# A change to a kernel

A Trainium2 kernel in raw Bass. Each change is traced through the code before it is run; then its result is given, and at the end why.

## The inputs

The reference program's inputs, by name, type and shape:

~~~text
x: float32 [32, 64, 256]
ctx_512: float32 [32, 1601, 128]
L0_xattn_Wq: float32 [256, 256]
L0_xattn_bq: float32 [256]
L0_xattn_Wk: float32 [128, 256]
L0_xattn_bk: float32 [256]
L0_xattn_Wv: float32 [128, 256]
L0_xattn_bv: float32 [256]
L0_xattn_Wo: float32 [256, 256]
L0_xattn_bo: float32 [256]
L0_attn_w_qkv: float32 [256, 768]
L0_ffn_gate_w: float32 [8, 256]
L0_ffn_rms_w: float32 [256]
L0_ffn_W1: float32 [8, 704, 256]
L0_ffn_W2: float32 [8, 704, 256]
L0_ffn_W3: float32 [8, 256, 704]
L1_xattn_Wq: float32 [256, 256]
L1_xattn_Wkv: float32 [512, 128]
L1_xattn_Wo: float32 [256, 256]
L1_attn_W_in: float32 [1024, 256]
L1_attn_W_out: float32 [256, 512]
L1_attn_conv_w_fwd: float32 [512, 4]
L1_attn_conv_b_fwd: float32 [512]
L1_attn_Wx_fwd: float32 [96, 512]
L1_attn_Wdt_fwd: float32 [512, 64]
L1_attn_bdt_fwd: float32 [512]
L1_attn_A_log_fwd: float32 [512, 16]
L1_attn_D_fwd: float32 [512]
L1_attn_conv_w_rev: float32 [512, 4]
L1_attn_conv_b_rev: float32 [512]
L1_attn_Wx_rev: float32 [96, 512]
L1_attn_Wdt_rev: float32 [512, 64]
L1_attn_bdt_rev: float32 [512]
L1_attn_A_log_rev: float32 [512, 16]
L1_attn_D_rev: float32 [512]
L1_ffn_wi_w: float32 [1024, 256]
L1_ffn_wo_w: float32 [256, 1024]
L1_ffn_lora_As: float32 [8, 16, 256]
L1_ffn_lora_Bs: float32 [8, 1024, 16]
L1_ffn_top_k_indices: int32 [2]
L1_ffn_top_k_values: float32 [2]
~~~

## The kernel

This version passes the check below. Parts that the changes do not touch are left out, as marked.

~~~python
import concourse.bass as bass
from concourse import mybir
from concourse.alu_op_type import AluOpType as ALU
from contextlib import ExitStack
F32 = mybir.dt.float32
F32R = mybir.dt.float32r
U32 = mybir.dt.uint32
I32 = mybir.dt.int32
ACT = mybir.ActivationFunctionType
AX = mybir.AxisListType
ds = bass.ds
P = 128
B, LQ, D = 32, 64, 256
LKV, DC = 1601, 128
H, DH = 16, 16
TOK = B * LQ
NT = TOK // P
KD = D // P
NB = 512
NBLK = TOK // NB
TPB = NB // P
# ... lines 22 to 25 left out
NE, DE = 8, 704
# ... lines 27 to 33 left out
DI, NS, KC, R = 512, 16, 4, 64
CI = DI // P
# ... lines 36 to 39 left out
    def sb(name, shape, dt=F32):
        return ctx.enter_context(nc.sbuf_tensor(name, shape, dt))
    def ps(name, shape, dt=F32):
        return ctx.enter_context(nc.psum_tensor(name, shape, dt))
    def sem(name):
        s = ctx.enter_context(nc.semaphore(name))
        sem.taken.append(s)
        return s
    sem.taken = []
# ... lines 49 to 61 left out
def layer_norm(nc, tag, x_sb, xnT, ident, rms=None, rows=None, loads=None):
    UT = 4
    with ExitStack() as ctx:
        sb, ps, sem = alloc(nc, ctx)
# ... lines 66 to 178 left out
    sb, ps, sem = alloc(nc, ctx)
# ... lines 180 to 199 left out
        for n, (c, blk) in enumerate(parts):
# ... lines 201 to 209 left out
        for n, (c, blk) in enumerate(parts):
# ... lines 211 to 213 left out
def cross_attention(nc, tag, x_sb, ident, x_sel, pair_mask, ctxT, wq, wk, wv, wo, bq, bv, bo):
# ... lines 215 to 254 left out
    ORDER = PROLOGUE + [op for s in range(STEPS) for op in step_ops(s)] + [("P", STEPS - 1), ("S", B - 1), ("W", B // 2 - 1)]
    AT = {op: n for n, op in enumerate(ORDER)}
    READS = {"act": 0, "dve": 0}
    READ = []
# ... lines 259 to 262 left out
    with ExitStack() as ctx:
        sb, ps, sem = alloc(nc, ctx)
# ... lines 265 to 334 left out
        bias = sb(f"{tag}_bias", [P, D])
# ... lines 336 to 338 left out
        const_done = sem(f"{tag}_const_done")
# ... lines 340 to 343 left out
        act_free = sem(f"{tag}_act_free")
        dve_free = sem(f"{tag}_dve_free")
        max_done = sem(f"{tag}_max_done")
        score_ready = [sem(f"{tag}_score_ready{ph}") for ph in range(2)]
        exp_done = sem(f"{tag}_exp_done")
# ... lines 349 to 352 left out
        def bank(op):
            return misc_ps[:, AT[op] % NMB, :]
        def last_maximum(b, n):
            return max((("M", b, n, j) for j in range(QUADS)), key=lambda op: AT[op])
        def made(e, op):
            e.wait_ge(misc_ready, AT[op] + 1)
        def read_out(e, op):
            reader, n = READ[AT[op]]
            e.wait_ge(act_free if reader == "act" else dve_free, n)
# ... lines 362 to 369 left out
        def _(pe):
            def open_bank(op):
                if AT[op] >= NMB:
                    read_out(pe, ORDER[AT[op] - NMB])
                return bank(op)
# ... lines 375 to 418 left out
            def spread_sums(op):
                b = op[1]
                dst = open_bank(op)
# ... lines 422 to 424 left out
            def project_out(op):
                dst = open_bank(op)
# ... lines 427 to 431 left out
            def weigh(op):
                s = op[1]
                g = s % NG
                dst = open_bank(op)
# ... lines 436 to 438 left out
                for h, i in enumerate(mine):
                    for r in range(GROUPS):
                        c, half = r // 2, r % 2
# ... lines 442 to 448 left out
            def scores(s):
# ... lines 450 to 463 left out
                def score(n, strips):
                    h, c = parts[n]
                    for j in strips:
                        rows = slice(j * 32, (j + 1) * 32)
# ... lines 468 to 526 left out
        def _(act):
# ... lines 528 to 536 left out
            def keep_values(op):
                g = op[1] % NG
                rows, n = slice(0, keys(tiles(g)[0])), len(tiles(g))
# ... lines 540 to 550 left out
            for s in range(STEPS):
                u, g = divmod(s, NG)
                rows, n = slice(0, keys(tiles(g)[0])), len(tiles(g)) * 2 * P
# ... lines 554 to 606 left out
        def _(dve):
# ... lines 608 to 626 left out
            HALF = GROUPS * LQ // 2
            def invert(op, half):
                read_out(dve, op)
                of = slice(half * HALF, (half + 1) * HALF)
# ... lines 631 to 639 left out
            def gather(op):
                b, g = divmod(op[1], NG)
                total = u_sb[:, b % 2, :, :].rearrange("p r q -> p (r q)")
                made(dve, op)
                if g == 0:
                    nc.vector.tensor_copy(total, bank(op)[:, 0:GROUPS * LQ]).then_inc(dve_free, 1)
                else:
                    read_out(dve, ("P", op[1] - 1))
                    nc.vector.tensor_tensor(total, bank(op)[:, 0:GROUPS * LQ], total, ALU.add).then_inc(dve_free, 1)
# ... lines 649 to 686 left out
def self_attention(nc, x_sb, ident, a):
    QUADS = 4
    HEAD_PAIRS = D // (2 * DH)
    HALF = HEAD_PAIRS // 2
    VB = 3
    with ExitStack() as ctx:
        sb, ps, sem = alloc(nc, ctx)
# ... lines 694 to 733 left out
        x_done = sem("s_x_done")
        block = open_block(nc, ctx, sem)
        FOLDS = 3
        def tokens(t):
            return slice(t * P, (t + 1) * P)
# ... lines 739 to 745 left out
        def _(pool):
            def add_up(t):
                pool.wait_ge(probs_done, t + 1)
                if t > 0:
                    pool.wait_ge(sums_done, t)
                w = probs[:, t % 2, :, :, :].rearrange("p n s k -> p (n s) k")
                nc.gpsimd.tensor_tensor(folded[:, :, 0:32], w[:, :, 0:32], w[:, :, 32:64], ALU.add).then_inc(fold_done, 1)
                pool.wait_ge(fold_done, FOLDS * t + 1)
                nc.gpsimd.tensor_tensor(folded[:, :, 0:16], folded[:, :, 0:16], folded[:, :, 16:32], ALU.add
                                        ).then_inc(fold_done, 1)
                pool.wait_ge(fold_done, FOLDS * t + 2)
                nc.gpsimd.tensor_tensor(folded[:, :, 0:8], folded[:, :, 0:8], folded[:, :, 8:16], ALU.add
                                        ).then_inc(fold_done, 1)
# ... lines 759 to 770 left out
        def _(pe):
            def project(t):
                if t > 0:
                    pe.wait_ge(kept, t)
                for c in range(2 * KD):
                    for k in range(KD):
                        ins = nc.tensor.matmul(qk_ps[:, c, :], w_sb[:, k, c * P:(c + 1) * P], xnT[:, k, tokens(t)],
                                               start=k == 0, stop=k == KD - 1)
                ins.then_inc(qk_done, 1)
                if t > 0:
                    pe.wait_ge(v_done, t)
                for k in range(KD):
                    ins = nc.tensor.matmul(value_ps[:, 0:D], xnT[:, k, tokens(t)], w_sb[:, k, 2 * D:3 * D],
                                           start=k == 0, stop=k == KD - 1)
                ins.then_inc(value_done, 1)
            def scores(t):
# ... lines 787 to 789 left out
                for c in range(KD):
                    for s in range(2):
                        for j in range(QUADS):
                            rows = slice(j * 32, (j + 1) * 32)
# ... lines 794 to 798 left out
            def turn(t):
                pe.wait_ge(probs_done, t + 1)
                for half in range(2):
                    if t + half > 0:
                        pe.wait_ge(pT_done, 2 * t + half)
                    for i in range(HALF):
                        ins = nc.tensor.transpose(
                            pT_ps[:, i, :], probs[:, t % 2, half * HALF + i, :, :].rearrange("p s k -> p (s k)"),
                            ident[:, :])
                    ins.then_inc(trans_done, 1)
# ... lines 809 to 834 left out
        def _(act):
            def keep(t):
# ... lines 837 to 839 left out
                for h in range(2):
                    nc.scalar.activation(qz[:, t % 2, :, h, :],
                                         qk_ps[:, 0:KD, :].rearrange("p c (s q) -> p (c s) q", q=LQ), ACT.Copy,
                                         scale=mask[:, h:h + 1])
# ... lines 844 to 876 left out
        def _(dve):
# ... lines 878 to 889 left out
            def divide(t):
# ... lines 891 to 901 left out
                for s in range(2):
                    for h in range(2):
                        own = rows_of(h)
# ... lines 905 to 918 left out
        sb, ps, sem = alloc(nc, ctx)
# ... lines 920 to 940 left out
        sb, ps, inner_sem = alloc(nc, ctx)
# ... lines 942 to 969 left out
def route(nc, ctx, x_sb, ident, a, w1, w2, w3, rms_w, prob, slot, block_expert, slot_rows,
          rms_in, w_in, zeroed, zero_out, scattered):
    sb, ps, sem = alloc(nc, ctx)
    xnT = normed(nc, ctx, "m")
    rows = sb("m_rows", [P, NT, D])
# ... lines 975 to 1006 left out
    first = sb("m_first", [P, NT, NE])
# ... lines 1008 to 1014 left out
    before = sb("m_before", [P, NE, NT])
# ... lines 1016 to 1119 left out
def expert_blocks(nc, ctx, ident, w1, w2, w3, rms_w, block_expert, slot_rows, slot_out, w_in, scattered, stored):
    sb, ps, sem = alloc(nc, ctx)
    HN = DE // 2
    rows = sb("m_block_rows", [P, 2, D])
    yT = sb("m_yT", [P, 2, KD, P])
    gate = sb("m_gate", [P, 2, HN])
# ... lines 1126 to 1134 left out
    rows_turned = sem("m_rows_turned")
# ... lines 1136 to 1142 left out
    out_done = sem("m_out_done")
# ... lines 1144 to 1147 left out
    def steps(engine, step):
# ... lines 1149 to 1158 left out
    def _(sp):
# ... lines 1160 to 1162 left out
        def step(pair, j, b):
            n = pair * 2 + j
            if exists(b, 2):
                sp.wait_ge(rows_turned, n + 1)
                load(pair * 2 + 2, j)
            sp.wait_ge(out_done, n + 1)
            sp.dma_start(slot_out.rearrange("(b p) d -> b p d", p=P)[ds(n, 1), :, :].rearrange("b p d -> p (b d)"),
                         out[:, j, :]).then_inc(stored[j], 16)
# ... lines 1171 to 1174 left out
    def _(pe):
        def turn_rows(pair, j):
            n = pair * 2 + j
            pe.wait_ge(rows_in[j], pair * 16 + 16)
            pe.wait_ge(yT_done, n)
            for c in range(KD):
                ins = nc.tensor.transpose(yT_ps[:, c * P:(c + 1) * P], rows[:, j, c * P:(c + 1) * P], ident[:, :])
            ins.then_inc(rows_turned, 1)
# ... lines 1183 to 1195 left out
        def step(pair, j, b):
            n = pair * 2 + j
            pe.wait_ge(h_done, n + 1)
            pe.wait_ge(hT_done, n * 2)
            for c in range(EC):
                m = ELAST if c == EC - 1 else P
                ins = nc.tensor.transpose(hT_ps[0:m, c // CB, c % CB * P:(c % CB + 1) * P],
                                          h[:, :, :].rearrange("p a n -> p (a n)")[:, c * P:c * P + m], ident[:, :])
                if c in (CB - 1, EC - 1):
                    ins.then_inc(h_turned, 1)
            if exists(b, 1):
                products(pair + (1 if j else 0), 1 - j)
            if exists(b, 2):
                turn_rows(pair + 1, j)
            e = pe.value_load(block_expert[0:1, ds(n, 1)], min_val=0, max_val=NE - 1)
            pe.wait_ge(hT_done, n * 2 + 2)
            pe.wait_ge(out_done, n)
            for c in range(EC):
                m = ELAST if c == EC - 1 else P
                ins = nc.tensor.matmul(out_ps[:, 0:D], hT[0:m, c, :],
                                       w3[0:m, ds(e, 1), c, :].rearrange("p e n -> p (e n)"),
                                       start=c == 0, stop=c == EC - 1)
            ins.then_inc(out_made, 1)
# ... lines 1219 to 1224 left out
    def _(act):
        def take_rows(n, j):
            act.wait_ge(rows_turned, n + 1)
# ... lines 1228 to 1230 left out
        def silu(n):
            act.wait_ge(up_done, n + 1)
            act.wait_ge(h_done, n)
            nc.scalar.activation(gate[:, :, :], up_ps[:, :, 0:HN], ACT.Silu).then_inc(gate_done, 1)
        def step(pair, j, b):
            n = pair * 2 + j
            act.wait_ge(h_turned, n * 2 + 1)
            act.wait_ge(out_made, n)
            nc.scalar.activation(hT[:, 0:CB, :].rearrange("p c n -> p (c n)"), hT_ps[:, 0, :], ACT.Copy
                                 ).then_inc(hT_done, 1)
            if exists(b, 1):
                silu(n + 1)
            if exists(b, 2):
                take_rows(n + 2, j)
# ... lines 1245 to 1247 left out
        steps(act, step)
    @block.vector
    def _(dve):
        def hidden(n):
            dve.wait_ge(gate_done, n + 1)
            dve.wait_ge(h_turned, n * 2)
            nc.vector.tensor_tensor(h[:, :, :], mul_ps[:, :, 0:HN], gate[:, :, :], ALU.mult).then_inc(h_done, 1)
        def step(pair, j, b):
            n = pair * 2 + j
            dve.wait_ge(h_turned, n * 2 + 2)
            dve.wait_ge(out_made, n)
            nc.vector.tensor_copy(hT[:, CB, :], hT_ps[:, 1, 0:P])
            nc.vector.tensor_copy(hT[0:ELAST, CB + 1, :], hT_ps[0:ELAST, 1, P:2 * P]).then_inc(hT_done, 1)
            if exists(b, 1):
                hidden(n + 1)
            dve.wait_ge(out_made, n + 1)
            if b is None or b > 1:
                dve.wait_ge(stored[j], pair * 16)
            nc.vector.tensor_copy(out[:, j, :], out_ps[:, 0:D]).then_inc(out_done, 1)
        hidden(0)
        steps(dve, step)
def mamba(nc, x_sb, ident, a):
    with ExitStack() as ctx:
        sb, _, outer_sem = alloc(nc, ctx)
# ... lines 1272 to 1289 stand in the diff
    with ExitStack() as ctx:
# ... lines 1291 to 1296 stand in the diff
            sp.dma_start(win[:, :, :], a["b_win"]).then_inc(w_in, 16)
            sp.dma_start(wout[:, :, :], a["b_wout"]).then_inc(dir_in, 16)
            for d, tag in enumerate("fr"):
                sp.dma_start(wx[:, d, :, :], a[f"b{tag}_wx"]).then_inc(dir_in, 16)
                sp.dma_start(wdt[:, d, :], a[f"b{tag}_wdt"]).then_inc(dir_in, 16)
                sp.dma_start(vecs[:, d, :, :], a[f"b{tag}_vecs"]).then_inc(dir_in, 16)
                sp.dma_start(a_log[:, d, :, :], a[f"b{tag}_a_log"]).then_inc(dir_in, 16)
        layer_norm(nc, "ln_b", x_sb, xnT, ident, loads=loads)
        x_ps = ps("b_x_ps", [P, 2, NB])
        z_ps = ps("b_z_ps", [P, 2, NB])
        dbl_ps = ps("b_dbl_ps", [ROWS, 2, NB])
        zeroed = sem("b_zeroed")
        x_done = sem("b_x_done")
# ... lines 1310 to 1319 left out
        def _(sp):
            with sp.Fori(0, NBLK) as blk:
                for d in range(2):
                    tokens = ds(blk * NB, NB)
                    sp.wait_ge(rows_done, blk * 2 + d + 3)
                    sp.dma_start(b_rows[d, :, tokens], xdbl[R:R + NS, d, tokens]).then_inc(rows_out, 16)
            sp.wait_ge(rows_out, NBLK * 2 * 16)
        @block.tensor
        def _(pe):
            pe.wait_ge(w_in, 16)
            pe.wait_ge(dir_in, 16 * DIR_LOADS)
# ... lines 1331 to 1356 left out
        def _(act):
            act.wait_ge(zeroed, 1)
            def silu(blk, c):
                for d in range(2):
                    act.wait_ge(conv_step, blk * (CI * 2 * KC) + (c * 2 * KC + 2 * (KC - 1) + d + 1))
                    t = xc[:, d, c, ds(blk * NB, NB)]
                    nc.scalar.activation(t, t, ACT.Silu).then_inc(xc_done, 1)
            def take_rows(blk):
                for d in range(2):
                    act.wait_ge(dbl_done, blk * 2 + d + 1)
                    nc.scalar.activation(xdbl[:, d, ds(blk * NB, NB)], dbl_ps[:, d, :], ACT.Copy).then_inc(rows_done, 1)
            def input_block(blk, first=False):
                for c in range(CI):
                    act.wait_ge(x_done, blk * CI + (c + 1))
                    if not first or c > 1:
                        act.wait_ge(conv_step, blk * (CI * 2 * KC) + (c - 1) * 2 * KC)
# ... lines 1373 to 1375 left out
                    nc.scalar.activation(zs[:, c, ds(blk * NB, NB)], z_ps[:, c % 2, :], ACT.Silu).then_inc(z_moved, 1)
                    if c > 0:
                        silu(blk, c - 1)
                    elif not first:
                        silu(blk - 1, CI - 1)
                    if c == CI - 1 and not first:
                        take_rows(blk - 1)
            input_block(0, first=True)
            with act.Fori(1, NBLK) as blk:
                input_block(blk)
            silu(NBLK - 1, CI - 1)
            take_rows(NBLK - 1)
        @block.vector
        def _(dve):
            nc.vector.memset(xpad[:, :, :, 0:KC - 1], 0.0)
            nc.vector.memset(xpad[:, :, :, KC - 1 + LQ:], 0.0).then_inc(zeroed, 1)
            def convolve(blk, c):
                dve.wait_ge(x_moved, blk * CI + (c + 3))
                for tap in range(KC):
                    for d in range(2):
                        out = by_sequence(xc[:, d, c, ds(blk * NB, NB)])
                        off = KC - 1 - tap + KC - 1 if d else tap
                        window = xpad[:, c % 2, :, off:off + LQ]
                        if tap == 0:
                            ins = nc.vector.tensor_scalar(out, window, vecs[:, d, c, 0:1], vecs[:, d, c, KC:KC + 1],
                                                          ALU.mult, ALU.add)
                        else:
                            dve.wait_ge(conv_step, blk * (CI * 2 * KC) + (c * 2 * KC + 2 * (tap - 1) + d + 1))
                            ins = nc.vector.scalar_tensor_tensor(out, window, vecs[:, d, c, tap:tap + 1], out,
                                                                 ALU.mult, ALU.add)
                        ins.then_inc(conv_step, 1)
            dve.wait_ge(dir_in, 16 * DIR_LOADS)
            for c in range(CI):
                convolve(0, c)
            with dve.Fori(1, NBLK) as blk:
                for c in range(CI):
                    convolve(blk, c)
# ... lines 1413 to 1431 stand in the diff
    decay_ps = ps("b_decay_ps", [P, 2, NB])
    a_done = sem("b_a_done")
# ... lines 1434 to 1458 stand in the diff
        return p // NBLK, p % NBLK
    def inside(p):
# ... lines 1461 to 1615 stand in the diff
            for c in range(CI):
                ins = nc.vector.tensor_scalar(diag[:, d, c, :], ident[:, :], vecs[:, d, c, KC + 2:KC + 3], None, ALU.mult)
# ... lines 1618 to 1686 stand in the diff
        sb, ps, sem = alloc(nc, ctx)
        xnT = normed(nc, ctx, "f")
        wi = sb("f_wi", [P, KD, FF])
        wo = sb("f_wo", [P, CF, D])
        wk = sb("f_wk", [P, TOPK, KD, FF])
        lora_a = sb("f_lora_a", [RANK, TOPK, D])
        lora_b = sb("f_lora_b", [RANK, TOPK, FF])
        index = sb("f_index", [1, TOPK], I32)
        value = sb("f_value", [P, TOPK])
        i_in = sem("f_i_in")
        w_in = sem("f_w_in")
        lora_in = sem("f_lora_in")
        def loads(sp):
            sp.dma_start(index[:, :], a["f_index"]).then_inc(i_in, 16)
# ... lines 1701 to 1704 left out
            for k in range(TOPK):
                e = sp.value_load(index[0:1, k:k + 1], min_val=0, max_val=NE - 1)
# ... lines 1707 to 1710 left out
        layer_norm(nc, "ln_f", x_sb, xnT, ident, loads=loads)
# ... lines 1712 to 1724 left out
        out_ps = ps("f_out_ps", [P, TPB, NB])
# ... lines 1726 to 1740 left out
        x_done = sem("f_x_done")
# ... lines 1742 to 1744 left out
        def part(blk):
            return slice(blk * NB, (blk + 1) * NB)
        @block.tensor
        def _(pe):
# ... lines 1749 to 1757 left out
            with pe.Fori(0, NBLK) as blk:
# ... lines 1759 to 1770 left out
                pe.wait_ge(x_done, blk * TPB + TPB)
                for c in range(CF):
                    pe.wait_ge(h_lo_done, blk * CF + c + 3)
                    for i in range(TPB):
                        rows = slice(i * P, (i + 1) * P)
# ... lines 1776 to 1780 left out
        def _(act):
            def split_x(blk):
                nc.scalar.activation(x_hi[:, :, part(blk)], xnT[:, :, part(blk)], ACT.Copy).then_inc(x_hi_done, 1)
            split_x(0)
            for n, (k, c, cols) in enumerate(LORA):
                act.wait_ge(wk_done, n + 1)
                nc.scalar.activation(wk_hi[:, k, c, cols], wk[:, k, c, cols], ACT.Copy).then_inc(wk_hi_done, 1)
            act.wait_ge(w_in, 48)
            nc.scalar.activation(wo_hi[:, :, :], wo[:, :, :], ACT.Copy).then_inc(wo_hi_done, 1)
            for blk in range(1, NBLK):
                split_x(blk)
            def split_h(blk, c):
                act.wait_ge(h_done, blk * CF + c + 3)
                act.wait_ge(h_used, blk * CF + c + 1)
                nc.scalar.activation(h_hi[:, c, :], h[:, c % 2, :], ACT.Copy).then_inc(h_hi_done, 1)
# ... lines 1796 to 1804 left out
        def _(dve):
            def split_x(blk):
                dve.wait_ge(x_hi_done, blk + 1)
                nc.vector.tensor_tensor(x_lo[:, :, part(blk)], xnT[:, :, part(blk)], x_hi[:, :, part(blk)].bitcast(F32),
                                        ALU.subtract).then_inc(x_lo_done, 1)
# ... lines 1810 to 1832 left out
            with dve.Fori(0, NBLK) as blk:
# ... lines 1834 to 1847 left out
                for i in range(TPB):
                    x_t = x_sb[:, ds(blk * TPB + i, 1), :].rearrange("p a d -> p (a d)")
                    nc.vector.tensor_tensor(x_t, out_ps[:, i, 0:D], x_t, ALU.add).then_inc(x_done, 1)
def program(nc, a, out):
    with ExitStack() as ctx:
        sb, ps, sem = alloc(nc, ctx)
        x_sb = sb("x", [P, NT, D])
        ident = sb("ident", [P, P])
# ... lines 1856 to 1947 left out
~~~

## The check

Each version is built for the chip and then run in the instruction-level simulator with its race detector on. The run must end, and the outputs must be finite and agree with the reference within bounds. A version can fail by a data race, a semaphore race, a deadlock, NaN or inf, wrong values, a read of memory that it has not written, or a refusal by the build. The simulator fills memory that was never written with NaN and refuses most reads of bytes that still belong to an earlier tile.

## Change 1, to the kernel above

~~~diff
--- before.py
+++ after.py
@@ -1272,18 +1272,17 @@
         zs = sb("b_zs", [P, CI, TOK])
         xc = sb("b_xc", [P, 2, CI, TOK])
         xdbl = sb("b_xdbl", [R + 2 * NS, 2, TOK])
-        wx = sb("b_wx", [P, 2, CI, R + 2 * NS])
         wdt = sb("b_wdt", [R, 2, DI])
         wout = sb("b_wout", [P, CI, D])
         vecs = sb("b_vecs", [P, 2, CI, KC + 3])
         a_log = sb("b_a_log", [P, 2, CI, NS])
         b_rows = nc.dram_tensor("b_b_rows", (2, NS, TOK), F32, kind="Internal").ap()
         dir_in = outer_sem("b_dir_in")
-        project(nc, x_sb, ident, a, zs, xc, xdbl, wx, wdt, wout, vecs, a_log, b_rows, dir_in)
+        project(nc, x_sb, ident, a, zs, xc, xdbl, wdt, wout, vecs, a_log, b_rows, dir_in)
         recur(nc, ctx, outer_sem, x_sb, ident, zs, xc, xdbl, wdt, wout, vecs, a_log, b_rows)
 def by_sequence(ap):
     return ap.rearrange("p (s l) -> p s l", l=LQ)
-def project(nc, x_sb, ident, a, zs, xc, xdbl, wx, wdt, wout, vecs, a_log, b_rows, dir_in):
+def project(nc, x_sb, ident, a, zs, xc, xdbl, wdt, wout, vecs, a_log, b_rows, dir_in):
     SEQ = NB // LQ
     DIR_LOADS = 9
     ROWS = R + 2 * NS
@@ -1291,6 +1290,7 @@
         sb, ps, sem = alloc(nc, ctx)
         xnT = normed(nc, ctx, "b")
         win = sb("b_win", [P, KD, 2 * DI])
+        wx = sb("b_wx", [P, 2, CI, R + 2 * NS])
         xpad = sb("b_xpad", [P, 2, SEQ, PADL])
         w_in = sem("b_win_in")
         def loads(sp):
@@ -1413,19 +1413,22 @@
 def recur(nc, ctx, outer_sem, x_sb, ident, zs, xc, xdbl, wdt, wout, vecs, a_log, b_rows):
     sb, ps, sem = alloc(nc, ctx)
     PASSES = 2 * NBLK
-    TPH = TPB // 2
-    BY_ACT = TPB - 1
-    PARTS = NS * BY_ACT + 1
-    a_neg = sb("b_a_neg", [P, 2, CI, NS])
+    STATES = PASSES * NS
+    FIRST = 2
+    CAP = 80.0
+    TURNED = (1, 0, 3, 2)
+    READ = (0, 3, 2)
+    SUMMED = 1
+    OH = D // 2
+    a_neg = a_log
     diag = sb("b_diag", [P, 2, CI, P])
-    table = sb("b_table", [P, 1])
-    dt = sb("b_dt", [P, CI, NB])
+    dt = sb("b_dt", [P, 2, CI, NB])
     dtx = sb("b_dtx", [P, CI, NB])
     b_all = sb("b_b_all", [P, 2, NB])
     c_turned = sb("b_c_turned", [P, 2, NT, NS])
-    drive = sb("b_drive", [P, 2, CI, NB])
+    drive = sb("b_drive", [P, 3, 2, NB])
     state = sb("b_state", [P, 2, CI, NB])
-    read = sb("b_read", [P, BY_ACT, DI])
+    read = sb("b_read", [P, len(READ), DI])
     total = sb("b_total", [P, DI])
     acc_ps = ps("b_acc_ps", [P, CI, NB])
     turn_ps = ps("b_turn_ps", [P, 2, NB])
@@ -1434,25 +1437,22 @@
     const_done = sem("b_const_done")
     b_in = [sem(f"b_b_in{j}") for j in range(2)]
     step_done = sem("b_step_done")
-    abs_done = sem("b_abs_done")
+    raw_done = sem("b_raw_done")
+    cap_done = sem("b_cap_done")
+    excess_done = sem("b_excess_done")
     exp_done = sem("b_exp_done")
-    soft_done = sem("b_soft_done")
-    relu_done = sem("b_relu_done")
+    log_done = sem("b_log_done")
     dt_done = sem("b_dt_done")
     dtx_done = sem("b_dtx_done")
-    rows_turned = sem("b_rows_turned")
-    c_done = sem("b_c_done")
     edge_done = sem("b_edge_done")
     decay_done = sem("b_decay_done")
     drive_done = sem("b_drive_done")
     state_done = sem("b_state_done")
     turn_done = sem("b_turn_done")
-    read_done = sem("b_read_done")
-    total_done = sem("b_total_done")
+    act_free = sem("b_act_free")
+    dve_free = sem("b_dve_free")
     acc_done = sem("b_acc_done")
     y_done = sem("b_y_done")
-    out_done = sem("b_out_done")
-    x_done = sem("b_x_done")
     sem.taken.extend(outer_sem.taken)
     block = open_block(nc, ctx, sem)
     def direction(p):
@@ -1461,155 +1461,269 @@
         return slice(0, LQ - 1) if direction(p)[0] else slice(1, LQ)
     def tokens(p):
         return slice(direction(p)[1] * NB, (direction(p)[1] + 1) * NB)
-    def c_of(p, n, i):
+    def scratch(q):
+        return state[:, q, :, :] if q < FIRST else xc[:, 0, :, 0:NB]
+    def extra(k):
+        p, n = divmod(k, NS)
+        if n == 0 or n >= NS - 3:
+            return ("skip", 0 if n == 0 else n - (NS - 4))
+        if p == 0:
+            return None
+        steps, outs = ((1, 2, 11, 12), 3) if p == 1 else ((1, 2, 3, 4), 5)
+        if n in steps:
+            return ("step", p + 1, steps.index(n)) if p + 1 < PASSES else None
+        if outs <= n < outs + 2 * TPB:
+            return ("out", p - 1) + divmod(n - outs, 2)
+        return None
+    def softplus_at(p):
+        return ((13, 14), (13, 14), (14, 14, 15, 15), 15, (15, 15)) if p == 1 else ((5, 6), (7, 8), (8, 9, 10, 11), 12, (14, 14))
+    USES = [("rows", d) for d in range(2)]
+    for k in range(STATES):
+        USES += [("tile", k, i) for i in TURNED]
+        if extra(k) is not None and extra(k)[0] != "skip":
+            USES.append(extra(k))
+    USES += [("out", PASSES - 1, i, h) for i in range(TPB) for h in range(2)]
+    AT = {use: n for n, use in enumerate(USES)}
+    READS = {"act": 0, "dve": 0}
+    READ_AT = {}
+    for use in USES:
+        by = "dve" if use[0] == "out" or use[0] == "tile" and use[2] == SUMMED else "act"
+        READS[by] += 1
+        READ_AT[use] = (by, READS[by])
+    SUMS = []
+    for k in range(STATES):
+        if k > 0:
+            SUMS.append(("read", k - 1, 2))
+        if k > 0 and k % NS == 0:
+            SUMS.append(("total", k // NS - 1))
+        SUMS += [("read", k, 0), ("read", k, 1)]
+    SUMS += [("read", STATES - 1, 2), ("total", PASSES - 1)]
+    SUM_AT = {s: n + 1 for n, s in enumerate(SUMS)}
+    def bank(use):
+        return turn_ps[:, AT[use] % 2, :]
+    def made(e, use):
+        e.wait_ge(turn_done, AT[use] + 1)
+    def read_out(e, use):
+        by, n = READ_AT[use]
+        e.wait_ge(act_free if by == "act" else dve_free, n)
+    def c_of(k, i):
+        p, n = divmod(k, NS)
         d, blk = direction(p)
         return c_turned[:, d, blk * TPB + i, n:n + 1]
-    STATES = [(p, n) for p in range(PASSES) for n in range(NS)]
     @block.sync
     def _(sp):
-        for k, (p, n) in enumerate(STATES):
+        for k in range(STATES):
+            p, n = divmod(k, NS)
             if k >= 2:
-                sp.wait_ge(drive_done, (k - 1) * CI)
+                sp.wait_ge(drive_done, (k - 1) * 2)
             sp.dma_start(b_all[:, k % 2, :], b_rows[direction(p)[0], n:n + 1, tokens(p)].rearrange("n t -> (n t)")
                          .partition_broadcast(P)).then_inc(b_in[k % 2], 16)
     @block.tensor
     def _(pe):
-        pe.wait_ge(const_done, 1)
+        def open_bank(use):
+            if AT[use] >= 2:
+                read_out(pe, USES[AT[use] - 2])
+            return bank(use)
+        def step(q, c, dst):
+            d = direction(q)[0]
+            return nc.tensor.matmul(dst, wdt[:, d, c * P:(c + 1) * P], xdbl[0:R, d, tokens(q)], start=True, stop=True)
         def turn_rows():
             own = slice(R, R + 2 * NS)
             for d in range(2):
+                dst = open_bank(("rows", d))
                 for t in range(NT):
-                    ins = nc.tensor.transpose(turn_ps[:, d, t * 2 * NS:(t + 1) * 2 * NS], xdbl[own, d, t * P:(t + 1) * P],
+                    ins = nc.tensor.transpose(dst[:, t * 2 * NS:(t + 1) * 2 * NS], xdbl[own, d, t * P:(t + 1) * P],
                                               ident[own, own])
-            ins.then_inc(rows_turned, 1)
+                ins.then_inc(turn_done, 1)
         def turn(k, i):
-            if i == 0:
-                pe.wait_ge(state_done, (k + 1) * CI)
-            if i >= 2:
-                pe.wait_ge(read_done, k * BY_ACT + i - 1)
-            elif k > 0 and i == 0:
-                pe.wait_ge(read_done, k * BY_ACT)
-            elif k > 0:
-                pe.wait_ge(total_done, k)
+            dst = open_bank(("tile", k, i))
             for c in range(CI):
-                ins = nc.tensor.transpose(turn_ps[:, i % 2, c * P:(c + 1) * P], state[:, k % 2, c, i * P:(i + 1) * P],
-                                          ident[:, :])
+                ins = nc.tensor.transpose(dst[:, c * P:(c + 1) * P], state[:, k % 2, c, i * P:(i + 1) * P], ident[:, :])
             ins.then_inc(turn_done, 1)
-        def add_up(i, part):
+        def add_up(i, part, first=False):
             for c in range(CI):
                 ins = nc.tensor.matmul(acc_ps[:, c, i * P:(i + 1) * P], part[:, c * P:(c + 1) * P], ident[:, :],
-                                       start=False, stop=True, skip_group_check=True)
+                                       start=first, stop=True, skip_group_check=True)
             ins.then_inc(acc_done, 1)
-        def gather(k, i):
-            pe.wait_ge(read_done, k * BY_ACT + i + 1)
-            add_up(i, read[:, i, :])
-        def output(p):
+        def gather(k, r):
+            p, n = divmod(k, NS)
+            if n == 0 and r == 0:
+                if p > 0:
+                    pe.wait_ge(y_done, p * CI)
+                else:
+                    pe.wait_ge(raw_done, FIRST * CI)
+            read_out(pe, ("tile", k, READ[r]))
+            add_up(READ[r], read[:, r, :], first=n == 0 and r == 0)
+        def add_total(p):
+            read_out(pe, ("tile", (p + 1) * NS - 1, SUMMED))
+            add_up(SUMMED, total)
+        def output(use):
+            _, p, i, h = use
             d, blk = direction(p)
-            for i in range(TPB):
-                for c in range(CI):
-                    t = blk * TPB + i
-                    ins = nc.tensor.matmul(turn_ps[:, i // TPH, i % TPH * D:(i % TPH + 1) * D],
-                                           xc[:, d, c, t * P:(t + 1) * P], wout[:, c, :], start=c == 0, stop=c == CI - 1)
-                if i % TPH == TPH - 1:
-                    ins.then_inc(out_done, 1)
-        for p in range(PASSES):
-            d, blk = direction(p)
+            t = blk * TPB + i
+            dst = open_bank(use)
+            pe.wait_ge(y_done, (p + 1) * CI)
             for c in range(CI):
-                if p > 0:
-                    pe.wait_ge(y_done, (p - 1) * CI + c + 1)
-                nc.tensor.matmul(acc_ps[:, c, :], wdt[:, d, c * P:(c + 1) * P], xdbl[0:R, d, tokens(p)],
-                                 start=True, stop=True).then_inc(step_done, 1)
-            if p > 0:
-                output(p - 1)
+                ins = nc.tensor.matmul(dst[:, 0:OH], xc[:, d, c, t * P:(t + 1) * P], wout[:, c, h * OH:(h + 1) * OH],
+                                       start=c == 0, stop=c == CI - 1)
+            ins.then_inc(turn_done, 1)
+        def besides(k):
+            use = extra(k)
+            p = k // NS
+            if use is None:
+                return
+            if use[0] == "skip":
+                c = use[1]
+                nc.tensor.matmul(acc_ps[:, c, :], diag[:, direction(p)[0], c, :], xc[:, direction(p)[0], c, tokens(p)],
+                                 start=False, stop=True, skip_group_check=True)
+            elif use[0] == "step":
+                step(use[1], use[2], open_bank(use)).then_inc(turn_done, 1)
             else:
-                turn_rows()
+                output(use)
+        pe.wait_ge(const_done, 1)
+        for q in range(FIRST):
             for c in range(CI):
-                pe.wait_ge(relu_done, p * CI + c + 1)
-                nc.tensor.matmul(acc_ps[:, c, :], diag[:, d, c, :], xc[:, d, c, tokens(p)], start=True, stop=True)
-            if p > 0:
-                pe.wait_ge(x_done, p * 2)
-            else:
-                pe.wait_ge(c_done, 1)
-            for n in range(NS):
-                k = p * NS + n
-                turn(k, 0)
-                turn(k, 1)
-                if n > 0:
-                    gather(k - 1, 2)
-                turn(k, 2)
-                gather(k, 0)
-                turn(k, 3)
-                gather(k, 1)
-            gather((p + 1) * NS - 1, 2)
-            pe.wait_ge(total_done, (p + 1) * NS)
-            add_up(BY_ACT, total)
-        pe.wait_ge(y_done, PASSES * CI)
-        output(PASSES - 1)
+                if q > 0:
+                    pe.wait_ge(raw_done, c + 1)
+                step(q, c, acc_ps[:, c, :]).then_inc(step_done, 1)
+        turn_rows()
+        for k in range(STATES):
+            pe.wait_ge(state_done, (k + 1) * CI)
+            turn(k, 1)
+            turn(k, 0)
+            if k > 0:
+                gather(k - 1, 2)
+            if k > 0 and k % NS == 0:
+                add_total(k // NS - 1)
+            turn(k, 3)
+            turn(k, 2)
+            gather(k, 0)
+            besides(k)
+            gather(k, 1)
+        gather(STATES - 1, 2)
+        add_total(PASSES - 1)
+        for i in range(TPB):
+            for h in range(2):
+                output(("out", PASSES - 1, i, h))
     @block.scalar
     def _(act):
-        def make_decay(p, n, c):
-            q = (p * NS + n) * CI + c
+        def make_decay(k, c):
+            p, n = divmod(k, NS)
+            q = k * CI + c
             if n == 0:
                 act.wait_ge(dt_done, p * CI + c + 1)
+            if n == 0 and direction(p)[1] == 0 and c < 2:
+                act.wait_ge(edge_done, direction(p)[0] * 2 + c + 1)
             if q >= 2:
                 act.wait_ge(state_done, q - 1)
             nc.scalar.activation(by_sequence(decay_ps[:, c % 2, :])[:, :, inside(p)],
-                                 by_sequence(dt[:, c, :])[:, :, inside(p)], ACT.Exp,
+                                 by_sequence(dt[:, p % 2, c, :])[:, :, inside(p)], ACT.Exp,
                                  scale=a_neg[:, direction(p)[0], c, n:n + 1]).then_inc(decay_done, 1)
-        def read_tile(p, n, i):
-            k = p * NS + n
-            act.wait_ge(turn_done, k * TPB + i + 1)
+        def read_tile(k, r):
+            use = ("tile", k, READ[r])
+            made(act, use)
             if k > 0:
-                act.wait_ge(acc_done, p * PARTS + (n - 1) * BY_ACT + i + 1 if n > 0 else p * PARTS)
-            nc.scalar.activation(read[:, i, :], turn_ps[:, i % 2, :], ACT.Copy, scale=c_of(p, n, i)).then_inc(read_done, 1)
-        nc.scalar.activation(a_neg[:, :, :, :], a_log[:, :, :, :], ACT.Exp).then_inc(a_done, 1)
-        for p in range(PASSES):
-            d, blk = direction(p)
-            if p > 0:
-                act.wait_ge(drive_done, p * NS * CI)
-            bias = vecs[:, d, :, KC + 1:KC + 2]
+                act.wait_ge(acc_done, SUM_AT["read", k - 1, r])
+            nc.scalar.activation(read[:, r, :], bank(use), ACT.Copy, scale=c_of(k, READ[r])).then_inc(act_free, 1)
+        def keep_step(q, c, src):
+            return nc.scalar.activation(dt[:, q % 2, c, :], src, ACT.Identity, bias=vecs[:, direction(q)[0], c, KC + 1:KC + 2])
+        def exponential(q, c):
+            act.wait_ge(excess_done, q * CI + c + 1)
+            nc.scalar.activation(scratch(q)[:, c, :], scratch(q)[:, c, :], ACT.Exp).then_inc(exp_done, 1)
+        def logarithm(q, c):
+            act.wait_ge(exp_done, q * CI + c + 1)
+            nc.scalar.activation(scratch(q)[:, c, :], scratch(q)[:, c, :], ACT.Ln, bias=1.0).then_inc(log_done, 1)
+        def besides(k):
+            use = extra(k - 1) if k > 0 else None
+            if use is not None and use[0] == "step":
+                made(act, use)
+                keep_step(use[1], use[2], bank(use)).then_inc(act_free, 1)
+            p, n = divmod(k, NS)
+            if p > 0 and p + 1 < PASSES:
+                _, _, exps, logs, _ = softplus_at(p)
+                for c in range(CI):
+                    if exps[c] == n:
+                        exponential(p + 1, c)
+                if logs == n:
+                    for c in range(CI):
+                        logarithm(p + 1, c)
+        nc.scalar.activation(a_neg[:, :, :, :], a_neg[:, :, :, :], ACT.Exp).then_inc(a_done, 1)
+        for q in range(FIRST):
             for c in range(CI):
-                act.wait_ge(step_done, p * CI + c + 1)
-                nc.scalar.activation(dtx[:, c, :], acc_ps[:, c, :], ACT.Abs, bias=bias[:, c, :]).then_inc(abs_done, 1)
+                act.wait_ge(step_done, q * CI + c + 1)
+                keep_step(q, c, acc_ps[:, c, :]).then_inc(raw_done, 1)
+        for q in range(FIRST):
             for c in range(CI):
-                act.wait_ge(abs_done, p * CI + c + 1)
-                nc.scalar.activation(dtx[:, c, :], dtx[:, c, :], ACT.Exp, scale=-1.0).then_inc(exp_done, 1)
+                exponential(q, c)
+        for d in range(2):
+            made(act, ("rows", d))
+            nc.scalar.activation(c_turned[:, d, :, :], bank(("rows", d)).rearrange("p (t r) -> p t r", r=2 * NS)[:, :, NS:],
+                                 ACT.Copy).then_inc(act_free, 1)
+        for q in range(FIRST):
             for c in range(CI):
-                act.wait_ge(exp_done, p * CI + c + 1)
-                nc.scalar.activation(dtx[:, c, :], dtx[:, c, :], ACT.Ln, bias=1.0).then_inc(soft_done, 1)
-            if p == 0:
-                act.wait_ge(a_done, 2)
-            nc.scalar.activation(table[:, :], a_neg[:, 0, 0, 0:1], ACT.Exp)
-            act.wait_ge(edge_done, d + 1)
-            if p == 0:
-                act.wait_ge(rows_turned, 1)
-                nc.scalar.activation(c_turned[:, :, :, :],
-                                     turn_ps[:, :, :].rearrange("p d (t r) -> p d t r", r=2 * NS)[:, :, :, NS:], ACT.Copy
-                                     ).then_inc(c_done, 1)
-                act.wait_ge(c_done, 1)
-            for n in range(NS):
-                k = p * NS + n
-                for c in range(CI):
-                    make_decay(p, n, c)
-                    if n > 0 and c > 0:
-                        read_tile(p, n - 1, c - 1)
-            for i in range(BY_ACT):
-                read_tile(p, NS - 1, i)
+                logarithm(q, c)
+        act.wait_ge(a_done, 2)
+        act.wait_ge(act_free, 2)
+        for c in range(2):
+            make_decay(0, c)
+        for k in range(STATES):
+            if k > 0:
+                read_tile(k - 1, 0)
+            make_decay(k, 2)
+            if k > 0:
+                read_tile(k - 1, 1)
+            make_decay(k, 3)
+            if k > 0:
+                read_tile(k - 1, 2)
+            if k + 1 < STATES:
+                make_decay(k + 1, 0)
+            besides(k)
+            if k + 1 < STATES:
+                make_decay(k + 1, 1)
+        for r in range(len(READ)):
+            read_tile(STATES - 1, r)
     @block.gpsimd
     def _(pool):
-        def make_drive(k, c):
-            if k > 1:
-                pool.wait_ge(state_done, (k - 2) * CI + c + 2)
-            nc.gpsimd.tensor_tensor(drive[:, k % 2, c:c + 2, :], b_all[:, k % 2:k % 2 + 1, :].broadcast_to([P, 2, NB]),
-                                    dtx[:, c:c + 2, :], ALU.mult).then_inc(drive_done, 2)
-        for p in range(PASSES):
-            for n in range(NS):
-                k = p * NS + n
-                pool.wait_ge(b_in[k % 2], k // 2 * 16 + 16)
-                if n == 0:
-                    pool.wait_ge(dtx_done, p * CI + CI)
-                for c in range(0, CI, 2):
-                    make_drive(k, c)
+        def make_drive(k, half):
+            p, n = divmod(k, NS)
+            h = 2 * k + half
+            if n == 0:
+                pool.wait_ge(dtx_done, p * CI + half * 2 + 2)
+            if h >= 3:
+                pool.wait_ge(state_done, (h - 2) * 2)
+            nc.gpsimd.tensor_tensor(drive[:, h % 3, :, :], b_all[:, k % 2:k % 2 + 1, :].broadcast_to([P, 2, NB]),
+                                    dtx[:, half * 2:half * 2 + 2, :], ALU.mult).then_inc(drive_done, 1)
+        def cap(q, half):
+            read_out(pool, ("step", q, half * 2 + 1))
+            if q == FIRST:
+                pool.wait_ge(turn_done, AT["out", 0, TPB - 1, 1] + 1)
+            of = slice(half * 2, half * 2 + 2)
+            nc.gpsimd.tensor_scalar(scratch(q)[:, of, :], dt[:, q % 2, of, :], CAP, None, ALU.min).then_inc(cap_done, 2)
+        def excess(q, half):
+            pool.wait_ge(cap_done, q * CI + half * 2 + 2)
+            of = slice(half * 2, half * 2 + 2)
+            nc.gpsimd.tensor_tensor(dt[:, q % 2, of, :], dt[:, q % 2, of, :], scratch(q)[:, of, :], ALU.subtract
+                                    ).then_inc(excess_done, 2)
+        def join(q, half):
+            pool.wait_ge(excess_done, q * CI + half * 2 + 2)
+            pool.wait_ge(log_done, q * CI + half * 2 + 2)
+            of = slice(half * 2, half * 2 + 2)
+            nc.gpsimd.tensor_tensor(dt[:, q % 2, of, :], dt[:, q % 2, of, :], scratch(q)[:, of, :], ALU.add
+                                    ).then_inc(dt_done, 2)
+        for k in range(STATES):
+            p, n = divmod(k, NS)
+            pool.wait_ge(b_in[k % 2], k // 2 * 16 + 16)
+            for half in range(2):
+                make_drive(k, half)
+            if p > 0 and p + 1 < PASSES:
+                caps, excesses, _, _, joins = softplus_at(p)
+                for half in range(2):
+                    if caps[half] == n:
+                        cap(p + 1, half)
+                    if excesses[half] == n:
+                        excess(p + 1, half)
+                    if joins[half] == n:
+                        join(p + 1, half)
     @block.vector
     def _(dve):
         for d in range(2):
@@ -1618,69 +1732,91 @@
         ins.then_inc(const_done, 1)
         dve.wait_ge(a_done, 1)
         nc.vector.tensor_scalar(a_neg[:, :, :, :], a_neg[:, :, :, :], -1.0, None, ALU.mult).then_inc(a_done, 1)
-        def scan(p, n, c):
-            k = p * NS + n
-            dve.wait_ge(drive_done, k * CI + c // 2 * 2 + 2)
+        def clear_edge(d, j):
+            edge = slice(LQ - 1, LQ) if d else slice(0, 1)
+            nc.vector.memset(by_sequence(decay_ps[:, j, :])[:, :, edge], 0.0).then_inc(edge_done, 1)
+        def scan(k, c):
+            p = k // NS
+            h = 2 * k + c // 2
+            dve.wait_ge(drive_done, h + 1)
             dve.wait_ge(decay_done, k * CI + c + 1)
             if k > 1:
-                dve.wait_ge(turn_done, (k - 1) * TPB)
+                dve.wait_ge(turn_done, AT["tile", k - 2, TURNED[-1]] + 1)
             def order(ap):
                 return ap[:, ::-1] if direction(p)[0] else ap
-            nc.vector.tensor_tensor_scan(order(state[:, k % 2, c, :]), order(decay_ps[:, c % 2, :]), order(drive[:, k % 2, c, :]),
-                                         0.0, ALU.mult, ALU.add).then_inc(state_done, 1)
-        def sum_tile(p, n):
-            k = p * NS + n
-            tile = turn_ps[:, BY_ACT % 2, :]
+            nc.vector.tensor_tensor_scan(order(state[:, k % 2, c, :]), order(decay_ps[:, c % 2, :]),
+                                         order(drive[:, h % 3, c % 2, :]), 0.0, ALU.mult, ALU.add).then_inc(state_done, 1)
+        def sum_tile(k):
+            p, n = divmod(k, NS)
+            use = ("tile", k, SUMMED)
             if k == 0:
-                dve.wait_ge(c_done, 1)
-            dve.wait_ge(turn_done, (k + 1) * TPB)
+                dve.wait_ge(act_free, 2)
+            made(dve, use)
             if n == 0:
                 if p > 0:
-                    dve.wait_ge(acc_done, p * PARTS)
-                ins = nc.vector.tensor_scalar(total[:, :], tile, c_of(p, n, BY_ACT), None, ALU.mult)
+                    dve.wait_ge(acc_done, SUM_AT["total", p - 1])
+                ins = nc.vector.tensor_scalar(total[:, :], bank(use), c_of(k, SUMMED), None, ALU.mult)
             else:
-                dve.wait_ge(total_done, k)
-                ins = nc.vector.scalar_tensor_tensor(total[:, :], tile, c_of(p, n, BY_ACT), total[:, :], ALU.mult, ALU.add)
-            ins.then_inc(total_done, 1)
-        def add_output(p):
-            for i in range(2):
-                dve.wait_ge(out_done, p * 2 + i + 1)
-                t = direction(p)[1] * TPB + i * TPH
-                x_t = x_sb[:, t:t + TPH, :].rearrange("p a d -> p (a d)")
-                nc.vector.tensor_tensor(x_t, turn_ps[:, i, 0:TPH * D], x_t, ALU.add).then_inc(x_done, 1)
-        for p in range(PASSES):
-            d, blk = direction(p)
-            if blk == 0:
-                edge = slice(LQ - 1, LQ) if d else slice(0, 1)
-                for j in range(2):
-                    ins = nc.vector.memset(by_sequence(decay_ps[:, j, :])[:, :, edge], 0.0)
-                ins.then_inc(edge_done, 1)
-            for c in range(CI):
-                dve.wait_ge(abs_done, p * CI + c + 1)
-                nc.vector.tensor_scalar(dt[:, c, :], acc_ps[:, c, :], vecs[:, d, c, KC + 1:KC + 2], 0.0,
-                                        ALU.add, ALU.max).then_inc(relu_done, 1)
-            for c in range(CI + 1):
-                if c < CI:
-                    dve.wait_ge(relu_done, p * CI + c + 1)
-                    dve.wait_ge(soft_done, p * CI + c + 1)
-                    nc.vector.tensor_tensor(dt[:, c, :], dt[:, c, :], dtx[:, c, :], ALU.add).then_inc(dt_done, 1)
-                if c > 0:
-                    dve.wait_ge(dt_done, p * CI + c)
-                    nc.vector.tensor_tensor(dtx[:, c - 1, :], dt[:, c - 1, :], xc[:, d, c - 1, tokens(p)], ALU.mult
-                                            ).then_inc(dtx_done, 1)
-            if p > 0:
-                add_output(p - 1)
-            for n in range(NS):
-                for c in range(CI):
-                    if c == CI - 1 and n > 0:
-                        sum_tile(p, n - 1)
-                    scan(p, n, c)
-            sum_tile(p, NS - 1)
-            dve.wait_ge(acc_done, (p + 1) * PARTS)
+                read_out(dve, ("tile", k - 1, SUMMED))
+                ins = nc.vector.scalar_tensor_tensor(total[:, :], bank(use), c_of(k, SUMMED), total[:, :], ALU.mult, ALU.add)
+            ins.then_inc(dve_free, 1)
+        def gate(p):
+            d = direction(p)[0]
+            dve.wait_ge(acc_done, SUM_AT["total", p])
             for c in range(CI):
                 nc.vector.tensor_tensor(xc[:, d, c, tokens(p)], acc_ps[:, c, :], zs[:, c, tokens(p)], ALU.mult
                                         ).then_inc(y_done, 1)
-        add_output(PASSES - 1)
+        def make_dtx(q):
+            for c in range(CI):
+                dve.wait_ge(dt_done, q * CI + c + 1)
+                if q > 0:
+                    dve.wait_ge(drive_done, 2 * (q * NS - 1) + c // 2 + 1)
+                nc.vector.tensor_tensor(dtx[:, c, :], dt[:, q % 2, c, :], xc[:, direction(q)[0], c, tokens(q)], ALU.mult
+                                        ).then_inc(dtx_done, 1)
+        def add_output(use):
+            _, p, i, h = use
+            made(dve, use)
+            x_t = x_sb[:, direction(p)[1] * TPB + i, h * OH:(h + 1) * OH]
+            nc.vector.tensor_tensor(x_t, bank(use)[:, 0:OH], x_t, ALU.add).then_inc(dve_free, 1)
+        for j in range(2):
+            clear_edge(0, j)
+        for q in range(FIRST):
+            for c in range(CI):
+                dve.wait_ge(raw_done, q * CI + c + 1)
+                nc.vector.tensor_scalar(scratch(q)[:, c, :], dt[:, q % 2, c, :], CAP, None, ALU.min).then_inc(cap_done, 1)
+                dve.wait_ge(cap_done, q * CI + c + 1)
+                nc.vector.tensor_tensor(dt[:, q % 2, c, :], dt[:, q % 2, c, :], scratch(q)[:, c, :], ALU.subtract
+                                        ).then_inc(excess_done, 1)
+        for q in range(FIRST):
+            for c in range(CI):
+                dve.wait_ge(log_done, q * CI + c + 1)
+                nc.vector.tensor_tensor(dt[:, q % 2, c, :], dt[:, q % 2, c, :], scratch(q)[:, c, :], ALU.add
+                                        ).then_inc(dt_done, 1)
+            if q == 0:
+                make_dtx(0)
+        for k in range(STATES):
+            p, n = divmod(k, NS)
+            scan(k, 0)
+            if k > 0:
+                sum_tile(k - 1)
+            scan(k, 1)
+            if n == 1 and p > 0:
+                gate(p - 1)
+            if n == NS - 1 and p + 1 < PASSES:
+                make_dtx(p + 1)
+            scan(k, 2)
+            if k + 1 == NBLK * NS:
+                clear_edge(1, 0)
+            scan(k, 3)
+            if k + 1 == NBLK * NS:
+                clear_edge(1, 1)
+            if k > 0 and extra(k - 1) is not None and extra(k - 1)[0] == "out":
+                add_output(extra(k - 1))
+        sum_tile(STATES - 1)
+        gate(PASSES - 1)
+        for i in range(TPB):
+            for h in range(2):
+                add_output(("out", PASSES - 1, i, h))
 def feed_forward(nc, x_sb, ident, a):
     TOPK = 2
     with ExitStack() as ctx:
~~~

### Trace

1. Hunks in order.
 - `mamba`/`project`: `wx` moves from the outer scope into `project`'s scope.
 - `recur` buffers: `a_neg = a_log`; `table` goes; `dt` gets two pass slots; `drive` becomes three half-slots; `read` keeps three tiles.
 - Semaphores: `raw_done`, `cap_done`, `excess_done`, `log_done`, `act_free` and `dve_free` replace the old set.
 - Tables: `scratch`, `extra`, `softplus_at`, `USES`, `AT`, `READ_AT`, `SUMS`.
 - Sync: `drive_done` counts 2 per state.
 - PE: `turn_ps` banks go by `AT % 2`; steps, skips and outputs are interleaved in `besides`.
 - ACT: decays run ahead one state; exponentials and logarithms sit in `besides`.
 - Pool: drives plus `cap`, `excess`, `join`.
 - DVE: prologue softplus, `gate`, `make_dtx`, `add_output` and edges are moved.

2. `wx`. Its loads are in `loads(sp)` of `project`, under the name now allocated there. `recur` never names `wx`. Closed by the shortened argument list.

3. Space, in bytes per partition, for printed tensors live in `recur`. Outer: `x` 16384, `ident` 512, `zs` 32768, `xc` 65536, `xdbl` 16384, `wdt` 4096, `wout` 4096, `vecs` 224, `a_log` 512, sum 140512. Inner: `diag` 4096, `dt` 16384, `dtx` 8192, `b_all` 4096, `c_turned` 2048, `drive` 12288, `state` 16384, `read` 6144, `total` 2048, sum 71680. The total is 212192 against about 208 KiB, leaving about 600. The old printed sum was about 211684. The rest of `program` is left out, so whether other tensors take the remaining bytes stays open; the printed ones fit.

4. `turn_ps` use numbering. `USES` starts with rows 0 and 1 (AT 0, 1), then tiles (0,1), (0,0), (0,3), (0,2) at AT 2 to 5. PE issues exactly that order, and `besides(k)` follows `turn(k, 2)`, as `extra(k)` follows the tiles. Does the ACT count match? ACT reads tiles 0, 3, 2 of k-1, then the step `extra(k - 1)`; `READ_AT` numbers them the same way. DVE does `sum_tile(k - 1)`, then `add_output(extra(k - 1))`, also in table order. A bank is reopened only after `read_out(pe, USES[AT[use] - 2])`. Closed.

5. Accumulation in `acc_ps`. At n=0, `gather(k, 0)` runs with `first=True` on columns 0:128 of each bank; the Trainium skill's PSUM page says this clears the whole bank's bits. The skip for c=0 then adds on columns 0:128 and overwrites the others. `gather(k, 1)` adds in bank 0 and overwrites in banks 1 to 3. Skips c=1, 2, 3 come at n=13, 14, 15, with all their bits set. `SUMS` has the PE order: read(k-1,2), total, read(k,0), read(k,1). Sums are consistent.

6. Does PE stall at a pass start? At k=16, `gather(16, 0)` waits `y_done` 4, from `gate(0)` in DVE's k=17 after `scan(17, 1)`. That scan needs `drive_done` 35 and `decay_done` 70. `make_decay(17, 1)` is issued at the end of ACT's k=16 and needs only `state_done` 68, made by `scan(16, 3)`. `sum_tile(16)` needs tile (16,1), turned before the gather. `gate(0)` needs only `add_total(0)`, also earlier on PE. No cycle.

7. Prologue. `step(1, c)` waits `raw_done` c+1 before overwriting `acc_ps`. `dt` is kept by ACT, capped into `state[:, q]` by DVE after `raw_done`; excess, exp and ln follow with `cap_done`, `excess_done`, `exp_done` waits. DVE adds and raises `dt_done` to 8, four for pass 0 and four for pass 1. The first scan writes `state` only afterwards on the same queue. `make_decay(0, 0)` waits `dt_done` 1; `make_decay(16, 0)` waits 5. Both are met.

8. Drives. `drive_done` becomes h+1. Slot h%3 was last read by the scans of h-3, complete at `state_done` (h-2)*2, which is the wait. Sync's reuse of `b_all[k % 2]` needs both drives of k-2, count (k-1)*2. Closed.

9. The first in-loop softplus is for pass 2, made during p=1 (k=16..31). `extra` puts steps at n=1, 2, 11, 12 and outputs of pass 0 at n=3..10. `softplus_at(1)` gives caps (13,14), excesses (13,14), exps (14,14,15,15), logs 15, joins (15,15). `cap(2, 0)` at k=29 waits for the step read and for `turn_done` of pass 0's last output, so the scratch in `xc[:, 0, :, 0:NB]` is free. `excess_done` reaches 10 at k=29 and 12 at k=30. `exponential(2, 0)` and `(2, 1)` run in ACT's `besides(30)`.

10. Is the logarithm early enough for the next pass's decays? ACT's trip k=31 (p=1, n=15) ends with `make_decay(k + 1, 0)`, then `besides(k)`, then `make_decay(k + 1, 1)`. The call `make_decay(32, 0)` has p=2, n=0, so it executes `act.wait_ge(dt_done, p * CI + c + 1)`, that is 9. The count is 8 from the DVE prologue. The only other increments are in `join`, on Pool.

11. `join(2, 0)` at Pool's k=31 first executes `pool.wait_ge(log_done, q * CI + half * 2 + 2)`, that is 10. `log_done` is 8 after ACT's prologue. The ninth increment comes from `logarithm(2, 0)`, called only where `logs == n`, n=15, so in `besides(31)`. ACT reaches `besides(31)` only after passing the wait for `dt_done` 9, and its queue is in order. ACT waits for Pool and Pool waits for ACT. Could another increment lift `dt_done`? Joins are called as `join(p + 1, half)` with p > 0, and pass 2 is the first, so none can.

12. Does the same cycle arise for later passes? For p=2 the tuple has logs 12 and joins (14,14), so `besides(44)` makes the logarithms well before `make_decay(48, 0)` in trip 47. Only the p=1 timetable is too late. DVE's `make_dtx(2)` in trip 31 also waits `dt_done` 9 and joins the stall.

13. Remaining places: cleared edges for d=1 follow `scan(63, 2)` and `scan(63, 3)`, and `make_decay(64, c)` waits `edge_done` 3 and 4. The `dt[:, 0]` slot is rewritten for pass 2 by ACT after its own pass 0 decays. No printed line up to trip 31 shows an earlier unordered access.

14. Weighing: the space margin is thin but not shown exceeded. The wait cycle between `dt_done` 9 and `log_done` 10 is fixed by program order on ACT and holds on every schedule. The forecast is a deadlock at the boundary between passes 1 and 2.

Verdict before the run: it deadlocks (chance of passing: 3 in 100).

### Result

The version deadlocked.

~~~text
DeadlockException: Deadlock detected!
simulate(): machine quiescent with 5 timeline(s) still parked — deadlock:
  Core 0: PL waits for ACT, ACT waits for PL.
  The program has branches, so an instruction said to be still to come may never run.
  Core 0: PL is stuck at I-62913 (EventSemaphore, just before kernel.py:1711): b_log_done (Sem111) is 8 and must be >= 10. ACT I-60948 (Activation, kernel.py:1635) would add 1, but comes 5 instructions after I-60941, where ACT is stuck; 23 more instructions would add to it.
  Core 0: ACT is stuck at I-60941 (EventSemaphore, just before kernel.py:1619): b_dt_done (Sem110) is 8 and must be >= 9. PL I-62914 (TensorTensor, kernel.py:1711) would add 2, but comes 1 instruction after I-62913, where PL is stuck; 11 more instructions would add to it.
  Core 0: PE is stuck at I-56393 (EventSemaphore, just before kernel.py:1541): b_state_done (Sem133) is 126 and must be >= 128. DVE I-64187 (TensorScalarPtr, kernel.py:1747) would add 1, but comes 9 instructions after I-64173, where DVE is stuck; 385 more instructions would add to it.
  Core 0: SP is stuck at I-54977 (DMACopy, kernel.py:1519): b_drive_done (Sem134) is 64 and must be >= 66. PL I-62921 (TensorTensor, kernel.py:1694) would add 1, but comes 5 instructions after I-62913, where PL is stuck; 191 more instructions would add to it.
  Core 0: DVE is stuck at I-64173 (EventSemaphore, just before kernel.py:1774): b_dt_done (Sem110) is 8 and must be >= 9. PL I-62914 (TensorTensor, kernel.py:1711) would add 2, but comes 1 instruction after I-62913, where PL is stuck; 11 more instructions would add to it.
~~~

## Trying a fix

Steps 10 and 11 found it: PL, stuck with `b_log_done` at 8 of 10, and ACT, stuck with `b_dt_done` at 8 of 9, hold each other. The p=1 timetable must make the logarithms in `besides(30)`; later passes already have room, so only that tuple changes.

~~~diff
--- before.py
+++ after.py
@@ -1477,5 +1477,5 @@
         return None
     def softplus_at(p):
-        return ((13, 14), (13, 14), (14, 14, 15, 15), 15, (15, 15)) if p == 1 else ((5, 6), (7, 8), (8, 9, 10, 11), 12, (14, 14))
+        return ((13, 14), (13, 14), (14, 14, 14, 14), 14, (15, 15)) if p == 1 else ((5, 6), (7, 8), (8, 9, 10, 11), 12, (14, 14))
     USES = [("rows", d) for d in range(2)]
     for k in range(STATES):
~~~

ACT's `besides(30)` now waits for `excess_done` 12, made by Pool in k=30 from steps that ACT kept by `besides(29)`, so no cycle forms there. `log_done` reaches 12 before trip 31, both joins can run, and `make_decay(32, 0)` is released. Counts and space stay unchanged. The remaining risk is a race or wrong values after trip 31, which the deadlock hid; the printed waits of later passes look ordered. Chance of passing: 86 in 100.

The patched version failed with a data race.

~~~text
RaceCondition: Single-core race (core 0)
WRITE(b_decay_ps) without proper synchronization with prior op READ(b_decay_ps) which is DVE instruction #3853, but this WRITE is only synchronized with DVE instructions through #3846.
Prior Instruction I-64861 : DVE TensorScalarPtr wait:S[b_turn_done]>=286 out=[dt.float32@b_state_set+3072:[[4096, 128], [1, 512]]] in=[dt.float32@b_decay_ps_set:[[1024, 128], [1, 512]], 0, dt.float32@b_drive_set+1024:[[3072, 128], [1, 512]]] op0=AluOpType.mult reverse0=False op1=AluOpType.add reverse1=False apply_transpose=False is_tensor_scalar_addr=False is_scalar_tensor_tensor=True is_tensor_tensor_scan=True negate_second_output=False  update:S[b_state_done]++1
Current Instruction I-64862 : DVE Memset out=[dt.float32@b_decay_ps_set+63:[[1024, 128], [64, 8]]] mode=Const constant=0  update:S[b_edge_done]++1
~~~

### A second try, on top of the first

The first try's deadlock is gone; another fault that it hid now shows. The message names a `b_decay_ps` read by a DVE scan, I-64861, followed directly by the DVE memset I-64862, which writes from column 63. The scan's `b_turn_done` bound 286 and the edge at column `LQ - 1` match `scan(63, 2)` and `clear_edge(1, 0)`. Step 13 took queue order as enough, but the memset has no wait that covers the scan. `scan(63, 3)` and `clear_edge(1, 1)` have the same slip. The change set it off by moving the clear into the loop. A repair can make each clear wait for its own scan: `state_done` 255 for j=0 and 256 for j=1. Putting the wait inside `clear_edge` for d=1 mends both and leaves the prologue clears alone.

~~~diff
--- before.py
+++ after.py
@@ -1735,4 +1735,6 @@
         def clear_edge(d, j):
             edge = slice(LQ - 1, LQ) if d else slice(0, 1)
+            if d:
+                dve.wait_ge(state_done, NBLK * NS * CI - 1 + j)
             nc.vector.memset(by_sequence(decay_ps[:, j, :])[:, :, edge], 0.0).then_inc(edge_done, 1)
         def scan(k, c):
~~~

`scan(k, c)` raises `state_done` to k*CI + c + 1, so with k=63 the scans of banks 0 and 1 complete at 255 and 256, exactly the new bounds. Both scans are issued before their waits, so DVE cannot lock itself. ACT still waits for `edge_done` 3 and 4 before the first d=1 decays. The remaining risk lies in passes 4 to 7, which no run has reached; their printed reuses look covered by waits. Chance of passing: 86 in 100.

The patched version passed the check.

The runs confirm both causes: the first patch let the program go past trip 31, and with the second it passed the check; it was not run on a chip. The patched version cures both faults. It gives up the spread of ACT's exponentials over two trips, and it makes DVE wait for each scan before its d=1 clear. The first try's remark that the printed waits of later passes look ordered was wrong for these clears.

## Why change 1 failed

A queue that stops at a wait cannot issue an increment placed behind it, as the deadlock message shows for PL and ACT. Before the change ACT made a pass's logarithms before that pass's first decay, and no decay was prefetched across a pass boundary. A chip would hang too (not run); the Trainium skill's page on debugging hangs names unsatisfiable semaphore waits as a cause.

The second rule is the check's: a write over bytes that an earlier compute instruction of the same engine reads needs a wait or an explicit drain that covers the read. Before the change DVE cleared the edge only after `dve.wait_ge(acc_done, (p + 1) * PARTS)`, which PE could satisfy only after the pass's last scans. No run shows whether a chip would meet this second race.

The trace in hindsight. The forecast was right for the version as run, and by the real cause; steps 10 and 11 decided it. Step 11 is wrong in one detail: `join(2, 0)` first waits for `excess_done` 10, which Pool had made at k=29, and only then for `log_done` 10; the cycle is the same. Step 12's remark that `make_dtx(2)` joins the stall also matches the message.

Step 13 looked at the later edges only by issue order. The first try's run shows that this was not enough: the clear after `scan(63, 2)` raced with that scan.

One statement of step 5 is false: the skips for c=1, 2, 3 do not come with all their bits set. Columns 128:256 of banks 1 to 3 belong to tile `SUMMED`, which PE adds only in `add_total` after the pass's last state, so their bits are still clear at n=13, 14, 15. The skip overwrites there and sets the bits, and `add_total` adds afterwards, so the conclusion that the sums are consistent still holds, and the patched version's passing agrees with it.

Step 3 left open whether tensors in left-out lines take the remaining bytes; the build went through, since the simulator ran, so space is settled.

To carry over. When work for the next pass is interleaved into a queue that also prefetches one state ahead, check at the pass boundary that the producer's call stands before the prefetched instruction that waits, through another engine, on its result. Check also that a write moved ahead of an old wait still has one that covers the last read of its bytes, even on the same engine.
